# A change to a kernel

A Trainium2 kernel in raw Bass. Each change is traced through the code before it is run; then its result is given, and at the end why.

## The inputs

From the reference program:

~~~python
kernel_name = 'mk_prb_d1_jaxref_r4_e74d09'
~~~

The reference program's inputs, by name, type and shape:

~~~text
L0_attn_x: float32 [4, 2048, 256]
L0_attn_Wq: float32 [256, 256]
L0_attn_bq: float32 [256]
L0_attn_Wk: float32 [256, 256]
L0_attn_bk: float32 [256]
L0_attn_Wv: float32 [256, 256]
L0_attn_bv: float32 [256]
L0_attn_Wo: float32 [256, 256]
L0_attn_bo: float32 [256]
L0_ffn_k0: bool [512, 1024]
L0_ffn_k1: bool [1024, 1024]
L0_ffn_k2: bool [1024, 256]
L0_ffn_s0: float32 []
L0_ffn_s1: float32 []
L0_ffn_s2: float32 []
~~~

## The kernel

This version passes the check below. Parts that the changes do not touch are left out, as marked.

~~~python
from contextlib import ExitStack
import numpy as np
import concourse.bass as bass
from concourse import mybir
ALU = mybir.AluOpType
ACT = mybir.ActivationFunctionType
AX = mybir.AxisListType
F32 = mybir.dt.float32
F32R = mybir.dt.float32r
BF16 = mybir.dt.bfloat16
U8 = mybir.dt.uint8
I32 = mybir.dt.int32
P = 128
B, N, D, H = 4, 2048, 256, 16
DH = D // H
T = B * N
G = B * H
F = 1024
C = 512
NC = T // C
CB = N // C
TT = C // P
DT = D // P
FT = F // P
KT = N // P
PARTS = 2
AUG = 3 * DH
ROWS = AUG + PARTS
EPS = 1e-5
ADDED = 2
SCALE = 1.0 / float(np.sqrt(np.float32(D)))
SAFE = 40.0
THETA = 10000.0
HEADS = 4
PASSES = G // HEADS
STEPS = HEADS * KT
PBUF = 4
BANKS = 3
FFN_FROM = 2
PIECES = 4
ACT_TURN = 25
SPLIT_AT = 44
SUMS = 2 * FT
GROUPS = SUMS + TT
def turns(with_projection):
    tasks = [(n, m, 1.0) for n in range(FT) for m in range(2 * DT)]
    if with_projection:
        tasks += [(GROUPS + t, m, 2.0) for t in range(TT) for m in range(DT)]
    tasks += [(FT + n, m, 1.0) for n in range(FT) for m in range(2 * FT)]
    tasks += [(SUMS + t, m, 0.5) for t in range(TT) for m in range(2 * FT)]
    size = {n: max(m for k, m, _ in tasks if k == n) + 1 for n, _, _ in tasks}
    rate = sum(cost for _, _, cost in tasks) / STEPS
    by_step, ends, spent, at = [], [], 0.0, 0
    for s in range(STEPS + FFN_FROM):
        turn = []
        while at < len(tasks) and (spent < rate * (s + 1 - FFN_FROM) - 1e-6 or s == STEPS + FFN_FROM - 1):
            turn.append(tasks[at][:2])
            spent += tasks[at][2]
            at += 1
        by_step.append(turn)
        ends.append([n for n, m in turn if m == size[n] - 1])
    order = [n for end in ends for n in end]
    return by_step, ends, {n: k for k, n in enumerate(order)}
TURNS, ENDS, ORDER = zip(*(turns(p) for p in (False, True)))
def groups_before(i, projects):
    return (GROUPS + TT) * i - CB * TT if projects else GROUPS * i
def ahead(b, r, n):
    return (b, r + n) if r + n < CB else (b + 1, r + n - CB)
def exists(last_batch, r, n):
    return not last_batch or r + n < CB
def prepare(nc, a, w, scratch):
    ctx = ExitStack()
    with ctx:
        def sb(name, shape, dt):
            return ctx.enter_context(nc.sbuf_tensor(name, shape, dt))
        def sem(name):
            return ctx.enter_context(nc.semaphore(name))
        x_chunk = sb("x_chunk", [P, 2, TT, D], F32)
        stats = sb("stats", [P, 2, TT, 6], F32)
        mean2 = sb("mean2", [P, 2, TT], F32)
        diff = sb("diff", [P, 2, TT], F32)
        var = sb("var", [P, 2, TT], F32)
        eps = sb("eps", [P, 1], F32)
        minus_one = sb("minus_one", [P, 1], F32)
        std = sb("std", [P, 2, TT], F32)
        rstd = sb("rstd", [P, 2, TT], F32)
        shift_ln = sb("shift_ln", [P, 2, TT], F32)
        xn = sb("xn", [P, 2, TT, D], F32)
# ... lines 89 to 105 left out
        k0 = sb("k0", [P, 2 * DT, F], U8)
        k1 = sb("k1", [P, FT, F], U8)
        k2 = sb("k2", [P, FT, D], U8)
        d0 = sb("d0", [P, DT, F], BF16)
        s_in = sb("s_in", [P, 3], F32)
        sign = sb("sign", [P, 3], F32)
        size = sb("size", [P, 3], F32)
        sign2 = sb("sign2", [P, 3], F32)
        sign_n = sb("sign_n", [P, 3], F32)
# ... lines 115 to 124 left out
        ps_t = ctx.enter_context(nc.psum_tensor("ps_t", [P, DT, C], F32))
        ps_p = ctx.enter_context(nc.psum_tensor("ps_p", [P, 2, C], F32))
        ps_v = ctx.enter_context(nc.psum_tensor("ps_v", [P, TT, D], F32))
        ps_n = ctx.enter_context(nc.psum_tensor("ps_n", [P, 2, C], F32))
# ... lines 129 to 178 left out
        def _(sp):
            sp.dma_start(ident[:], a["ident"]).then_inc(ident_loaded, 16)
            for n, name in enumerate(("Wq", "Wk")):
                sp.dma_start(wqk[:, n], a[name].rearrange("(k p) n -> p k n", p=P)).then_inc(weights_loaded, 16)
            for n, name in enumerate(("bq", "bk")):
                sp.dma_start(bqk[:, n], a[name].rearrange("(m p) -> p m", p=P), allow_slow_non_contiguous=True).then_inc(weights_loaded, 16)
            sp.dma_start(per_head_f[:], a["per_head"]).then_inc(weights_loaded, 16)
            sp.dma_start(wv[:], a["Wv"].rearrange("(k p) n -> p k n", p=P)).then_inc(weights_loaded, 16)
            sp.dma_start(cos[:], a["cos"]).then_inc(tables_loaded, 16)
            sp.dma_start(sin[:], a["sin"]).then_inc(tables_loaded, 16)
            for n, name in enumerate(("s0", "s1", "s2")):
                sp.dma_start(s_in[:, n:n + 1], a[name].broadcast_to([P, 1])).then_inc(ffn_loaded, 16)
            sp.dma_start(k0[:], a["k0"].rearrange("(k p) n -> p k n", p=P)).then_inc(ffn_loaded, 16)
# ... lines 192 to 200 left out
            with sp.Fori(0, B) as b:
                for r in range(CB):
# ... lines 203 to 205 left out
                    for j in range(4):
# ... lines 207 to 210 left out
                        sp.wait_ge(parts_ready, 16 * b + (4 * r + j + 3))
                        sp.dma_start((q_out if j < DT else k_out)[b, j % DT, r], parts[:, j % 2].bitcast(F32)).then_inc(parts_stored[j % 2], 16)
            sp.wait_ge(fill_ready, 2)
            sp.dma_start(scratch["shift"][0], fill[:].bitcast(F32)).then_inc(fill_stored, 16)
# ... lines 215 to 223 left out
            def deviation(n, u):
                act.wait_ge(var_ready, n + 1)
                nc.scalar.activation(std[:, u], var[:, u], ACT.Sqrt, bias=eps[:, 0:1], scale=1.0 / D).then_inc(std_ready, 1)
            def normalise(b, r):
                u = r % 2
                act.wait_ge(ln_ready, 4 * b + (r + 1))
                act.wait_ge(xn_used, 4 * b + (r + 1))
                for t in range(TT):
                    last = nc.scalar.activation(xn[:, u, t], x_chunk[:, u, t], ACT.Identity,
                                                bias=shift_ln[:, u, t:t + 1], scale=rstd[:, u, t:t + 1])
                last.then_inc(xn_ready, 1)
            def load_x(b, r, then):
                u = r % 2
                act.wait_ge(xn_ready, 4 * b + (r + 1))
                act.dma_start(x_chunk[:, u], x_c[then[0], then[1]]).then_inc(chunk_loaded[u], 16)
            def transposed(b, r):
                u = r % 2
                act.wait_ge(xn_used, 4 * b + (r + 3))
                act.wait_ge(xnT_stored[u], 32 * b + 16 * (r // 2 + 1))
                nc.scalar.activation(xnT[:, u].rearrange("p k n -> p (k n)"), ps_t[:].rearrange("p k n -> p (k n)"),
                                     ACT.Copy).then_inc(xnT_ready, 1)
# ... lines 245 to 290 left out
        def _(pe):
            def turn(b, r):
                u = r % 2
                pe.wait_ge(xn_ready, 4 * b + (r + 1))
                for t in range(TT):
                    for k in range(DT):
                        last = nc.tensor.transpose(ps_t[:, k, t * P:(t + 1) * P], xn[:, u, t, k * P:(k + 1) * P], ident[:])
                last.then_inc(xn_used, 1)
# ... lines 299 to 329 left out
            pe.wait_ge(worst_ready, 1)
            nc.tensor.transpose(ps_t[0:1, 0, 0:P], worst[:], ident[:]).then_inc(worst_turned, 1)
            pe.wait_ge(bound_ready, 1)
            nc.tensor.matmul(ps_t[0:G, 1, 0:1], ones[:], bound[:], start=True, stop=True).then_inc(bound_spread, 1)
        @block.gpsimd
        def _(pool):
            pool.wait_ge(tables_loaded, 32)
            pool.sem_inc(turn_done, 8)
            with pool.Fori(0, B) as b:
                for r in range(CB):
                    for j in range(4):
# ... lines 341 to 343 left out
                        if j == ADDED + 1:
                            pool.wait_ge(turn_done, 16 * b + (n + 7))
                        nc.gpsimd.tensor_tensor(by_cos[:, j % 2], qk[:, n % 8], cos[:, at], ALU.mult).then_inc(turn_step, 1)
                        pool.wait_ge(swap_done, 16 * b + (n + 1))
                        nc.gpsimd.tensor_tensor(swapped[:, j % 2], swapped[:, j % 2], sin[:, at], ALU.mult).then_inc(turn_step, 1)
                        if j == ADDED:
                            continue
# ... lines 351 to 356 left out
        def _(dve):
            steps = [0]
            def done(ins, on=None):
                steps[0] += 1
                ins.then_inc(bound_step, 1)
                dve.wait_ge(bound_step, steps[0])
# ... lines 363 to 386 left out
            def factors(bb, rr):
                u, n = rr % 2, 4 * bb + rr
                dve.wait_ge(std_ready, n + 1)
                nc.vector.reciprocal(rstd[:, u], std[:, u]).then_inc(rstd_done, 1)
                dve.wait_ge(rstd_done, n + 1)
                nc.vector.scalar_tensor_tensor(out=shift_ln[:, u], in0=mean2[:, u], scalar=-0.5, in1=rstd[:, u],
                                               op0=ALU.mult, op1=ALU.mult).then_inc(ln_ready, 1)
# ... lines 394 to 396 left out
            nc.vector.tensor_copy(per_head[:], per_head_f[:]).then_inc(consts_ready, 1)
            def swap(b, n):
                dve.wait_ge(qk_ready, 16 * b + (n + 1))
                dve.wait_ge(turn_done, 16 * b + (n + 7))
                dve.sem_inc(swap_begun, 1)
                nc.vector.stream_shuffle(swapped[:, n % 2], qk[:, n % 8], [i ^ 1 for i in range(32)]).then_inc(swap_done, 1)
            def keep_norms(b, r):
                dve.wait_ge(norm_done, 4 * b + (r + 2))
                dve.wait_ge(norm_used, 4 * b + (r + 2))
                nc.vector.tensor_tensor(norms[:], norms[:], ps_n[:, r % 2], ALU.max).then_inc(norm_used, 1)
            def split(b, n):
                x, p = turned[:, n % 2], parts[:, n % 2]
                if n % 4 == ADDED:
                    dve.wait_ge(turn_done, 16 * b + (n + 8))
                    dve.wait_ge(turn_step, 32 * b + (2 * n + 2))
                    dve.wait_ge(parts_ready, 16 * b + (n + 1))
                    nc.vector.tensor_tensor(x, by_cos[:, n % 2], swapped[:, n % 2], ALU.add).then_inc(turn_done, 1)
                dve.wait_ge(turn_done, 16 * b + (n + 9))
                dve.wait_ge(parts_stored[n % 2], 128 * b + 16 * (n // 2 + 1))
                nc.vector.tensor_copy(p[:, 0], x).then_inc(split_step, 1)
                dve.wait_ge(split_step, 16 * b + (n + 1))
                nc.vector.tensor_tensor(p[:, 1], x, p[:, 0].bitcast(F32), ALU.subtract).then_inc(parts_ready, 1)
            def bound_scores():
                dve.wait_ge(worst_turned, 1)
                done(nc.vector.tensor_copy(worst_row[:], ps_t[0:1, 0, 0:P]))
                done(nc.vector.tensor_tensor(prod[:], worst_row[:, 0:P // 2], worst_row[:, P // 2:P], ALU.mult))
                nc.vector.tensor_reduce(bound2[:], prod[:], AX.X, ALU.max).then_inc(bound2_ready, 1)
                dve.wait_ge(bound2_ready, 1)
                nc.vector.tensor_scalar(w["loose"][:], bound2[:], (SAFE / SCALE) ** 2, 0.0, ALU.is_le, ALU.is_equal).then_inc(fill_ready, 1)
            def spread_bound():
                dve.wait_ge(bound_spread, 1)
                done(nc.vector.tensor_scalar(bcol[:], ps_t[0:G, 1, 0:1], -1.0, None, ALU.mult))
                nc.vector.tensor_scalar(fill[:], zero[:].bitcast(F32), bcol[:, 0:1], None, ALU.add).then_inc(fill_ready, 1)
            def batch(b, last_batch):
                for r in range(CB):
# ... lines 432 to 439 left out
                    if exists(last_batch, r, 2):
                        factors(*ahead(b, r, 2))
                    if not another:
                        keep_norms(b, r)
                        dve.wait_ge(norm_used, NC + 2)
                        nc.vector.tensor_reduce(worst[:], norms[:], AX.X, ALU.max).then_inc(worst_ready, 1)
                        split(b, n + 2)
                        bound_scores()
                    else:
                        split(b, n + 2)
                    if another:
                        keep_norms(b, r)
                        swap(b, n + 4)
                    split(b, n + 3)
                    if another:
                        swap(b, n + 5)
                    else:
                        spread_bound()
            sums(0, 1)
            swap(0, 0)
            factors(0, 1)
            swap(0, 1)
            dve.wait_ge(ffn_loaded, 16 * 6)
            nc.vector.tensor_tensor(d0[:], k0[:, 0:DT], k0[:, DT:2 * DT], ALU.subtract).then_inc(d0_ready, 1)
            done(nc.vector.tensor_scalar(sign2[:], s_in[:], 0.0, 2.0, ALU.is_ge, ALU.mult))
            done(nc.vector.tensor_scalar(sign[:], sign2[:], -1.0, None, ALU.add))
            done(nc.vector.tensor_tensor(size[:], s_in[:], sign[:], ALU.mult))
            done(nc.vector.tensor_scalar(sign2[:], sign[:], 2.0, None, ALU.mult))
            done(nc.vector.tensor_scalar(scale01[:], size[:, 0:1], size[:, 1:2], 8.0, ALU.mult, ALU.mult))
            done(nc.vector.tensor_tensor(w["scale"][:], scale01[:], s_in[:, 2:3], ALU.mult))
            nc.vector.tensor_scalar(sign_n[:], sign[:], -1.0, None, ALU.mult).then_inc(signs_ready, 1)
            with dve.Fori(0, B - 1) as b:
                batch(b, False)
            batch(B - 1, True)
def maxima(nc, w, scratch):
    ctx = ExitStack()
    with ctx:
        def sb(name, shape, dt):
            return ctx.enter_context(nc.sbuf_tensor(name, shape, dt))
        def sem(name):
            return ctx.enter_context(nc.semaphore(name))
# ... lines 481 to 484 left out
        ps = ctx.enter_context(nc.psum_tensor("ps_max", [P, 2, N], F32))
# ... lines 486 to 494 left out
        def _(sp):
            loose = sp.value_load(w["loose"][0:1, 0:1], min_val=0, max_val=1)
            with sp.If(loose > 0):
                with sp.Fori(0, G) as g:
# ... lines 499 to 505 left out
                    for n in range(PARTS):
                        sp.dma_start(shift_out[g, n], parts[:, n].bitcast(F32), allow_slow_non_contiguous=True).then_inc(shift_stored, 16)
                sp.wait_ge(shift_stored, 16 * PARTS * (G + 1))
        @block.tensor
        def _(pe):
            loose = pe.value_load(w["loose"][0:1, 0:1], min_val=0, max_val=1)
            with pe.If(loose > 0):
                pe.sem_inc(scores_ready, KT)
                with pe.Fori(0, G) as g:
                    pe.wait_ge(rows_loaded, 16 * 4 * g + 16 * 4)
                    for t in range(KT):
                        pe.wait_ge(scores_used, KT * g + (t + 1))
                        for c in range(CB):
                            last = nc.tensor.matmul(ps[:, t % 2, c * C:(c + 1) * C], q_rows[:, t * P:(t + 1) * P],
                                                    k_rows[:, c * C:(c + 1) * C], start=True, stop=True)
                        last.then_inc(scores_ready, 1)
                pe.wait_ge(scores_used, KT * G + 2)
        @block.vector
        def _(dve):
            loose = dve.value_load(w["loose"][0:1, 0:1], min_val=0, max_val=1)
            with dve.If(loose > 0):
                dve.sem_inc(scores_used, 2)
                dve.sem_inc(shift_stored, 16 * PARTS)
                with dve.Fori(0, G) as g:
                    for t in range(KT):
                        dve.wait_ge(scores_ready, KT * g + (KT + t + 1))
                        nc.vector.tensor_reduce(least[:, t:t + 1], ps[:, t % 2], AX.X, ALU.max, negate=True).then_inc(scores_used, 1)
                    dve.wait_ge(scores_used, KT * g + (KT + 2))
                    dve.wait_ge(shift_stored, 16 * PARTS * g + 16 * PARTS)
# ... lines 535 to 537 left out
GROUP_ROWS = P // 2
LOADS = 2 * (2 + 4)
def heads_of(scratch):
    return (scratch[name].rearrange("a (g d) n -> g a d n", d=DH) for name in ("k", "q"))
def load_rows(sp, scratch, g, q_rows, k_rows, loaded):
    k_head, q_head = heads_of(scratch)
    shift = scratch["shift"].rearrange("a g (h w n) -> g w a h n", w=2, n=C)
    q_half = scratch["q"].rearrange("a (g d) (h w n) -> g a w d h n", d=DH, w=2, n=C)
    for w in range(2):
        at = GROUP_ROWS * w
        sp.dma_start(k_rows[at:at + 2 * DH, :].bitcast(F32), k_head[g]).then_inc(loaded, 16)
        sp.dma_start(k_rows[at + 2 * DH:at + AUG, :].bitcast(F32), k_head[g, 0]).then_inc(loaded, 16)
        sp.dma_start(q_rows[at:at + DH].bitcast(F32), q_half[g, 0, w]).then_inc(loaded, 16)
        sp.dma_start(q_rows[at + DH:at + 2 * DH].bitcast(F32), q_half[g, 0, w]).then_inc(loaded, 16)
        sp.dma_start(q_rows[at + 2 * DH:at + AUG].bitcast(F32), q_half[g, 1, w]).then_inc(loaded, 16)
        sp.dma_start(q_rows[at + AUG:at + ROWS].bitcast(F32), shift[g, w]).then_inc(loaded, 16)
def attend(nc, a, w, scratch, out):
    ctx = ExitStack()
    with ctx:
        def sb(name, shape, dt):
            return ctx.enter_context(nc.sbuf_tensor(name, shape, dt))
        def sem(name):
            return ctx.enter_context(nc.semaphore(name))
# ... lines 561 to 565 left out
        sums = sb("sums", [P, 2, C], F32)
        xT = sb("xT", [P, DT, C], F32)
        xT_hi = sb("xT_hi", [P, DT, C], F32R)
        xT_lo = sb("xT_lo", [P, DT, C], F32R)
        h1_hi = sb("h1_hi", [P, FT, C], F32R)
        h1_lo = sb("h1_lo", [P, FT, C], F32R)
        h2_hi = sb("h2_hi", [P, FT, C], F32R)
        h2_lo = sb("h2_lo", [P, FT, C], F32R)
        rest = sb("rest_sum", [P, TT, D], F32)
        bo = sb("bo", [P, D], F32)
        wo = sb("wo", [P, DT, D], F32)
        bv = sb("bv", [P, DT], F32)
        headsT = sb("headsT", [P, DT, C], F32)
        y = sb("y", [P, TT, D], F32)
        bv_wide = y[:, 0].rearrange("p (k n) -> p k n", k=DT)
        last_headsT = probs[:, :, 0:DT * C].rearrange("p r (k n) -> p r k n", k=DT)
        last_y = probs[:, :, DT * C:DT * C + TT * D].rearrange("p r (t d) -> p r t d", t=TT)
        ps_s = ctx.enter_context(nc.psum_tensor("ps_s", [P, 2, 2, C], F32))
        ps_o = ctx.enter_context(nc.psum_tensor("ps_o", [P, C], F32))
        ps_f = ctx.enter_context(nc.psum_tensor("ps_f", [P, BANKS, C], F32))
        rows_loaded = [sem(f"rows_loaded{u}") for u in range(2)]
        v_loaded = [sem(f"v_loaded{u}") for u in range(2)]
        consts_loaded = sem("out_consts_loaded")
        xT_loaded = sem("xT_loaded")
        x_loaded = sem("x_loaded")
        y_loaded = sem("y_loaded")
        last_loaded = [sem(f"last_loaded{r}") for r in range(CB)]
        bv_spread = sem("bv_spread")
        bias_made = sem("bias_made")
        bias_ready = sem("bias_ready")
        rows_set = sem("rows_set")
        ones_set = sem("ones_set")
        turn_begun = sem("turn_begun")
        scores_ready = sem("scores_ready")
        probs_ready = sem("probs_ready")
        pv_done = sem("pv_done")
        raw_ready = sem("raw_ready")
        tail_begun = sem("tail_begun")
        sums_spread = sem("sums_spread")
        sums_inverted = sem("sums_inverted")
        heads_ready = sem("heads_ready")
        heads_stored = [sem(f"heads_stored{u}") for u in range(2)]
        xT_high = sem("xT_high")
        xT_split = sem("xT_split")
        group_done = sem("group_done")
        high_ready = sem("high_ready")
        group_used = sem("group_used")
        rest_ready = sem("rest_ready")
        rest_stored = sem("rest_stored")
        y_stored = sem("y_stored")
        last_done = sem("last_done")
        last_ready = sem("last_ready")
        v_src = scratch["v"]
        out_rows = scratch["heads"].rearrange("(g d) n -> g d n", d=DH)
        xT_src = scratch["xnT"].rearrange("(b r) (k p) n -> b r p k n", r=CB, p=P)
        x_src = a["x"].rearrange("b (r t p) d -> b r p t d", p=P, t=TT)
        rest_out = scratch["rest"].rearrange("(b r t p) d -> b r p t d", b=B, p=P, t=TT)
        heads_src = scratch["heads"].rearrange("(b k p) (r n) -> b r p k n", b=B, p=P, n=C)
        y_out = out.rearrange("b (r t p) d -> b r p t d", p=P, t=TT)
        block = ctx.enter_context(nc.Block())
        @block.sync
        def _(sp):
            def load_head(g, u):
                load_rows(sp, scratch, g, q_rows[:, u], k_rows[:, u], rows_loaded[u])
            def load_v(g, u):
                sp.dma_start(v_ones[:, u, :, 0:DH], v_src[g]).then_inc(v_loaded[u], 16)
            def store_head(i, j):
                u = j % 2
                sp.wait_ge(heads_ready, HEADS * i + (j + 1))
                for c in range(CB):
                    sp.dma_start(out_rows[HEADS * i + j, :, c * C:(c + 1) * C], heads[32 * c:32 * c + DH, u]).then_inc(heads_stored[u], 16)
            def one_pass(b, r, last):
                i = CB * b + r
                projects = not (type(b) is int and b == 0)
                sp.wait_ge(rest_stored, 16 * i + 16)
                sp.sem_inc(turn_begun, 1)
                sp.dma_start(rest[:], x_src[b, r]).then_inc(x_loaded, 16)
                if projects:
                    for u in range(2):
                        sp.wait_ge(heads_stored[u], 2 * 16 * CB * CB * b + 16 * CB)
                        sp.sem_inc(turn_begun, 1)
                    sp.wait_ge(y_stored, 16 * i - 16 * (CB - 1))
                    sp.sem_inc(turn_begun, 1)
                    sp.dma_start(headsT[:], heads_src[b - 1, r]).then_inc(y_loaded, 16)
                    sp.dma_start(y[:], rest_out[b - 1, r]).then_inc(y_loaded, 16)
                for j in range(HEADS):
                    u = j % 2
                    if not last or j < 2:
                        sp.wait_ge(scores_ready, 2 * STEPS * i + 2 * KT * (j + 1))
                        load_head(HEADS * i + (j + 2), u)
                        sp.wait_ge(pv_done, STEPS * i + (KT * (j + 1) + PBUF))
                        sp.sem_inc(turn_begun, 1)
                        load_v(HEADS * i + (j + 2), u)
                    if j == 1 and not last:
                        sp.wait_ge(xT_split, i + 1)
                        sp.sem_inc(turn_begun, 1)
                        sp.dma_start(xT[:], xT_src[b, r + 1] if r < CB - 1 else xT_src[b + 1, 0]).then_inc(xT_loaded, 16)
                    if j == 2 and projects:
                        sp.wait_ge(group_used, groups_before(i, True) + (ORDER[True][GROUPS + TT - 1] + 1 + BANKS))
                        sp.sem_inc(turn_begun, 1)
                        sp.dma_start(y_out[b - 1, r], y[:]).then_inc(y_stored, 16)
                    if j >= 1:
                        store_head(i, j - 1)
                sp.wait_ge(group_used, groups_before(i, projects) + (len(ORDER[projects]) + BANKS))
                sp.sem_inc(turn_begun, 1)
                sp.dma_start(rest_out[b, r], rest[:]).then_inc(rest_stored, 16)
                store_head(i, HEADS - 1)
            sp.wait_ge(rows_set, 1)
            load_head(0, 0)
            sp.dma_start(bo[:], a["bo"].rearrange("(o n) -> o n", o=1).broadcast_to([P, D])).then_inc(consts_loaded, 16)
            sp.dma_start(bv[:], a["bv"].rearrange("(k p) -> p k", p=P), allow_slow_non_contiguous=True).then_inc(consts_loaded, 16)
            sp.dma_start(wo[:], a["Wo"].rearrange("(k p) n -> p k n", p=P)).then_inc(consts_loaded, 16)
            load_v(0, 0)
            sp.dma_start(xT[:], xT_src[0, 0]).then_inc(xT_loaded, 16)
# ... lines 680 to 685 left out
            for r in range(CB):
                one_pass(0, r, False)
            with sp.Fori(1, B - 1) as b:
                for r in range(CB):
                    one_pass(b, r, False)
            for r in range(CB):
                one_pass(B - 1, r, r == CB - 1)
# ... lines 693 to 703 left out
        def _(act):
            def exponentials(i, s):
                for half in range(2):
                    act.wait_ge(scores_ready, 2 * STEPS * i + (2 * s + half + 1))
                    if half == 0:
                        act.wait_ge(pv_done, STEPS * i + (s + 1))
                    nc.scalar.activation(probs[:, s % PBUF, half * 2 * C:(half + 1) * 2 * C],
                                         ps_s[:, half].rearrange("p c n -> p (c n)"), ACT.Exp, scale=SCALE).then_inc(probs_ready, 1)
            for s in range(ACT_TURN):
                exponentials(0, s)
            with act.Fori(0, PASSES - 1) as i:
                for s in range(ACT_TURN, STEPS + ACT_TURN):
                    exponentials(i, s)
            for s in range(ACT_TURN, STEPS):
                exponentials(PASSES - 1, s)
        @block.tensor
        def _(pe):
            def scores(i, s, half):
                j, t = s // KT, s % KT
                u = j % 2
                if t == 0 and half == 0:
                    pe.wait_ge(rows_loaded[u], 16 * LOADS * 2 * i + 16 * LOADS * (j // 2 + 1))
                pe.wait_ge(probs_ready, 2 * STEPS * i + (2 * s + half + 1))
                for w in range(2):
                    rows = slice(GROUP_ROWS * w, GROUP_ROWS * w + ROWS)
                    last = nc.tensor.matmul(ps_s[:, half, w], k_rows[rows, u, t * P:(t + 1) * P],
                                            q_rows[rows, u, half], start=True, stop=True)
                last.then_inc(scores_ready, 1)
            def weigh(i, s):
                j, t = s // KT, s % KT
                u = j % 2
                if t == 0 and s == 0:
                    pe.wait_ge(ones_set, 1)
                if t == 0:
                    pe.wait_ge(v_loaded[u], 32 * i + 16 * (j // 2 + 1))
                    pe.wait_ge(raw_ready, HEADS * i + (j + 2))
                pe.wait_ge(probs_ready, 2 * STEPS * i + (2 * s + 4))
                for c in range(CB):
                    last = nc.tensor.matmul(ps_o[32 * c:32 * c + 2 * DH], v_ones[:, u, t], probs[:, s % PBUF, c * C:(c + 1) * C],
                                            start=(t == 0), stop=(t == KT - 1))
                last.then_inc(pv_done, 1)
            def beside(i, projects, n, m):
                k_th = ORDER[projects][n]
                before = groups_before(i, projects)
                bank = k_th % BANKS
                if m == 0:
                    pe.wait_ge(group_used, before + (k_th + 2 if k_th < BANKS - 1 else k_th + 1))
                    if n == 0:
                        pe.wait_ge(xT_split, i + 1)
                    if n == FT or n == SUMS:
                        pe.wait_ge(group_used, before + (ORDER[projects][n - 2] + 1 + BANKS))
                    if n == GROUPS:
                        pe.wait_ge(y_loaded, 32 * i - 32 * (CB - 1))
                if m == 2 * (FT - 1) and (n == FT or n == SUMS):
                    pe.wait_ge(group_used, before + (ORDER[projects][n - 1] + 1 + BANKS))
                if n < FT:
                    k, x, wt = m // 2, (xT_hi, xT_lo)[m % 2], w["w0"]
                    to, lhs, rhs, size = ps_f[:, bank], wt[:, k, n * P:(n + 1) * P], x[:, k], 2 * DT
                elif n < SUMS:
                    k, x, wt = m // 2, (h1_hi, h1_lo)[m % 2], w["w1"]
                    to, lhs, rhs, size = ps_f[:, bank], wt[:, k, (n - FT) * P:(n - FT + 1) * P], x[:, k], 2 * FT
                elif n < GROUPS:
                    k, x, t = m // 2, (h2_hi, h2_lo)[m % 2], n - SUMS
                    to, lhs, rhs, size = ps_f[:, bank, 0:D], x[:, k, t * P:(t + 1) * P], w["w2"][:, k], 2 * FT
                else:
                    t = n - GROUPS
                    to, lhs, rhs, size = ps_f[:, bank, 0:D], headsT[:, m, t * P:(t + 1) * P], wo[:, m], DT
                last = nc.tensor.matmul(to, lhs, rhs, start=(m == 0), stop=(m == size - 1))
                if m == size - 1:
                    last.then_inc(group_done, 1)
            def one_pass(i, projects, last=False):
                for s in range(FFN_FROM, STEPS + FFN_FROM, 2):
                    ahead_of = s < STEPS or not last
                    if ahead_of:
                        scores(i, s, 0)
                        scores(i, s, 1)
                    for n, m in TURNS[projects][s]:
                        beside(i, projects, n, m)
                    if ahead_of:
                        scores(i, s + 1, 0)
                    for n, m in TURNS[projects][s + 1]:
                        beside(i, projects, n, m)
                    if ahead_of:
                        scores(i, s + 1, 1)
                    weigh(i, s - 2)
                    weigh(i, s - 1)
            pe.sem_inc(pv_done, PBUF)
            for s in range(FFN_FROM):
                for half in range(2):
                    scores(0, s, half)
            pe.wait_ge(consts_loaded, 48)
            pe.wait_ge(bv_spread, 1)
            for k in range(DT):
                last = nc.tensor.matmul(ps_f[:, 0, 0:D], bv_wide[:, k], wo[:, k], start=(k == 0), stop=(k == DT - 1))
            last.then_inc(bias_made, 1)
            with pe.Fori(0, CB) as i:
                one_pass(i, False)
            with pe.Fori(CB, PASSES - 1) as i:
                one_pass(i, True)
            one_pass(PASSES - 1, True, last=True)
            pe.wait_ge(group_used, groups_before(PASSES, True) + BANKS)
            pe.wait_ge(raw_ready, G + 2)
            for r in range(CB):
                pe.wait_ge(last_loaded[r], 32)
                for t in range(TT):
                    if r > 0:
                        pe.wait_ge(last_ready, TT * (r - 1) + t + 1)
                    bank = (ps_f[:, t] if t < BANKS else ps_o)[:, 0:D]
                    for k in range(DT):
                        last = nc.tensor.matmul(bank, last_headsT[:, r, k, t * P:(t + 1) * P], wo[:, k], start=(k == 0), stop=(k == DT - 1))
                    last.then_inc(last_done, 1)
        @block.gpsimd
        def _(pool):
            nc.gpsimd.memset(v_ones[:, :, :, DH:2 * DH], 1.0).then_inc(ones_set, 1)
            pool.sem_inc(probs_ready, 2)
            pool.wait_ge(bias_ready, 1)
            def one_pass(i):
                for j in range(HEADS):
                    u = j % 2
                    if j == 0:
                        pool.wait_ge(x_loaded, 16 * i + 16)
                        for t in range(TT):
                            add = nc.gpsimd.tensor_tensor(rest[:, t], rest[:, t], bo[:], ALU.add)
                        add.then_inc(rest_ready, 1)
                    pool.wait_ge(sums_inverted, PIECES * HEADS * i + PIECES * (j + 1))
                    nc.gpsimd.tensor_tensor(heads[:, u], heads[:, u], sums[:, u], ALU.mult).then_inc(heads_ready, 1)
            with pool.Fori(0, PASSES) as i:
                one_pass(i)
        @block.vector
        def _(dve):
            def finish(i, j):
                u = j % 2
                dve.wait_ge(heads_stored[u], 32 * CB * i + 16 * CB * (j // 2 + 1))
                dve.wait_ge(pv_done, STEPS * i + (KT * (j + 1) + PBUF))
                nc.vector.tensor_copy(heads[:, u], ps_o[:]).then_inc(raw_ready, 1)
                dve.wait_ge(raw_ready, HEADS * i + (j + 3))
                dve.sem_inc(tail_begun, 1)
                nc.vector.stream_shuffle(sums[:, u], heads[:, u], [DH] * 32).then_inc(sums_spread, 1)
            def invert(i, j, piece):
                at = sums[:, j % 2, piece * (C // PIECES):(piece + 1) * (C // PIECES)]
                dve.wait_ge(sums_spread, HEADS * i + (j + 1))
                nc.vector.reciprocal(at, at).then_inc(sums_inverted, 1)
            def take(i, projects, n):
                k_th = ORDER[projects][n]
                bank = k_th % BANKS
                dve.wait_ge(group_done, groups_before(i, projects) + (k_th + 1))
                if n < SUMS:
                    hi, lo = ((h1_hi, h1_lo), (h2_hi, h2_lo))[n // FT]
                    hi, lo = hi[:, n % FT], lo[:, n % FT]
                    nc.vector.tensor_scalar(hi, ps_f[:, bank], 0.0, None, ALU.max).then_inc(high_ready, 1)
                    dve.wait_ge(high_ready, SUMS * i + (n + 1))
                    nc.vector.scalar_tensor_tensor(out=lo, in0=ps_f[:, bank], scalar=0.0, in1=hi.bitcast(F32),
                                                   op0=ALU.max, op1=ALU.subtract).then_inc(group_used, 1)
                elif n < GROUPS:
                    t = n - SUMS
                    if t == 0:
                        dve.wait_ge(rest_ready, i + 1)
                    nc.vector.scalar_tensor_tensor(out=rest[:, t], in0=ps_f[:, bank, 0:D], scalar=w["scale"][:, 0:1], in1=rest[:, t],
                                                   op0=ALU.mult, op1=ALU.add).then_inc(group_used, 1)
                else:
                    t = n - GROUPS
                    if t == 0:
                        dve.wait_ge(y_loaded, 32 * i - 32 * (CB - 1))
                    nc.vector.tensor_tensor(y[:, t], ps_f[:, bank, 0:D], y[:, t], ALU.add).then_inc(group_used, 1)
            def split(i):
                dve.wait_ge(xT_loaded, 16 * i + 16)
                nc.vector.tensor_copy(xT_hi[:], xT[:]).then_inc(xT_high, 1)
                dve.wait_ge(xT_high, i + 1)
                nc.vector.tensor_tensor(xT_lo[:], xT[:], xT_hi[:].bitcast(F32), ALU.subtract).then_inc(xT_split, 1)
            def one_pass(i, projects, last=False):
                for s in range(FFN_FROM, STEPS + FFN_FROM, 2):
                    for n in ENDS[projects][s] + ENDS[projects][s + 1]:
                        take(i, projects, n)
                    if s % KT == 0:
                        finish(i, s // KT - 1)
                    if s > KT and s % KT // 2 in range(1, PIECES + 1):
                        invert(i, s // KT - 1, s % KT // 2 - 1)
                    if s == SPLIT_AT and not last:
                        split(i + 1)
                for piece in range(PIECES):
                    invert(i, HEADS - 1, piece)
            nc.vector.memset(k_rows[:].bitcast(F32), 1.0).then_inc(rows_set, 1)
            dve.sem_inc(raw_ready, 2)
            dve.wait_ge(consts_loaded, 48)
            for k in range(DT):
                last = nc.vector.tensor_copy(bv_wide[:, k], bv[:, k:k + 1].broadcast_to([P, P]))
            last.then_inc(bv_spread, 1)
            split(0)
            dve.wait_ge(bias_made, 1)
            nc.vector.tensor_tensor(bo[:], bo[:], ps_f[:, 0, 0:D], ALU.add).then_inc(bias_ready, 1)
            dve.wait_ge(bias_ready, 1)
            dve.sem_inc(group_used, BANKS)
            with dve.Fori(0, CB) as i:
                one_pass(i, False)
            with dve.Fori(CB, PASSES - 1) as i:
                one_pass(i, True)
            one_pass(PASSES - 1, True, last=True)
            for r in range(CB):
                for t in range(TT):
                    bank = (ps_f[:, t] if t < BANKS else ps_o)[:, 0:D]
                    dve.wait_ge(last_done, TT * r + t + 1)
                    nc.vector.tensor_tensor(last_y[:, r, t], bank, last_y[:, r, t], ALU.add).then_inc(last_ready, 1)
def layer(nc, a, out):
    def dram(name, shape, dt):
        return nc.dram_tensor(name, shape, dt, kind="Internal").ap()
# ... lines 909 to 917 left out
    with ExitStack() as ctx:
        w = {
            "w0": ctx.enter_context(nc.sbuf_tensor("ffn_w0", [P, DT, F], F32R)),
            "w1": ctx.enter_context(nc.sbuf_tensor("ffn_w1", [P, FT, F], F32R)),
            "w2": ctx.enter_context(nc.sbuf_tensor("ffn_w2", [P, FT, D], F32R)),
            "scale": ctx.enter_context(nc.sbuf_tensor("ffn_scale", [P, 1], F32)),
            "loose": ctx.enter_context(nc.sbuf_tensor("loose", [1, 1], I32)),
# ... lines 925 to 928 left out
def tables():
    inv = np.float32(1.0) / np.float32(THETA) ** (np.arange(0, DH, 2, dtype=np.float32) / np.float32(DH))
    angle = np.arange(N, dtype=np.float32)[None, :] * np.repeat(inv.astype(np.float32), 2)[:, None]
    sign = np.where(np.arange(DH) % 2 == 0, np.float32(-1), np.float32(1))[:, None]
    cos = np.tile(np.cos(angle), (P // DH, 1)).astype(np.float32)
    sin = np.tile(np.sin(angle) * sign, (P // DH, 1)).astype(np.float32)
    same = (np.arange(P)[:, None] // DH == np.arange(32)[None, :] // (32 * DH // P)).astype(np.float32)
    return {"cos": cos, "sin": sin, "ident": np.eye(P, dtype=np.float32), "per_head": same}
INPUTS = {"x": "L0_attn_x", "Wq": "L0_attn_Wq", "bq": "L0_attn_bq", "Wk": "L0_attn_Wk", "bk": "L0_attn_bk", "Wv": "L0_attn_Wv",
          "bv": "L0_attn_bv", "Wo": "L0_attn_Wo", "bo": "L0_attn_bo", "k0": "L0_ffn_k0", "k1": "L0_ffn_k1", "k2": "L0_ffn_k2",
          "s0": "L0_ffn_s0", "s1": "L0_ffn_s1", "s2": "L0_ffn_s2"}
def kernel(**inputs):
    import concourse.bacc as bacc
    from concourse.bass_utils import run_bass_kernel_spmd
    nc = bacc.Bacc("TRN2", target_bir_lowering=False, num_devices=1)
    arrays, args = {}, {}
    for name, given in INPUTS.items():
# ... lines 946 to 951 left out
    for name, x in arrays.items():
        args[name[3:]] = nc.dram_tensor(name, x.shape, mybir.dt.from_np(x.dtype), kind="ExternalInput").ap()
    out = nc.dram_tensor("out_y", (B, N, D), F32, kind="ExternalOutput").ap()
    layer(nc, args, out)
    r = run_bass_kernel_spmd(nc, [arrays], core_ids=[0])
    return r.results[0]["out_y"]
~~~

## The check

Each version is built for the chip and then run in the instruction-level simulator with its race detector on. The run must end, and the outputs must be finite and agree with the reference within bounds. A version can fail by a data race, a semaphore race, a deadlock, NaN or inf, wrong values, a read of memory that it has not written, or a refusal by the build. The simulator fills memory that was never written with NaN and refuses most reads of bytes that still belong to an earlier tile. The race detector takes semaphore waits and drains, with what follows from them, as order. Queue order serves between TensorE's matmuls and transposes, except in the row-tile case below; on another engine it does not order a compute instruction's write after an earlier compute instruction's read, whatever the distance. It also counts as data races, when nothing orders them, two engines on one PSUM bank and 32-partition quadrant, reads included; two matmuls from different row tiles of one tiling mode into one bank and quadrant; and two Pool instructions in which different Q7 cores both read or both write the same 16 partitions, the cores being counted from each operand's start partition. A wait on an engine's compute instruction covers its earlier compute instructions. Most reads of SBUF or PSUM bytes last written under another tensor's name are refused, padding included.

## Change 1, to the kernel above

~~~diff
--- before.py
+++ after.py
@@ -42,26 +42,28 @@
 SPLIT_AT = 44
 SUMS = 2 * FT
 GROUPS = SUMS + TT
-def turns(with_projection):
-    tasks = [(n, m, 1.0) for n in range(FT) for m in range(2 * DT)]
-    if with_projection:
-        tasks += [(GROUPS + t, m, 2.0) for t in range(TT) for m in range(DT)]
-    tasks += [(FT + n, m, 1.0) for n in range(FT) for m in range(2 * FT)]
-    tasks += [(SUMS + t, m, 0.5) for t in range(TT) for m in range(2 * FT)]
-    size = {n: max(m for k, m, _ in tasks if k == n) + 1 for n, _, _ in tasks}
-    rate = sum(cost for _, _, cost in tasks) / STEPS
-    by_step, ends, spent, at = [], [], 0.0, 0
-    for s in range(STEPS + FFN_FROM):
-        turn = []
-        while at < len(tasks) and (spent < rate * (s + 1 - FFN_FROM) - 1e-6 or s == STEPS + FFN_FROM - 1):
-            turn.append(tasks[at][:2])
-            spent += tasks[at][2]
-            at += 1
-        by_step.append(turn)
-        ends.append([n for n, m in turn if m == size[n] - 1])
-    order = [n for end in ends for n in end]
-    return by_step, ends, {n: k for k, n in enumerate(order)}
-TURNS, ENDS, ORDER = zip(*(turns(p) for p in (False, True)))
+FIRST, PROJECT, SECOND, THIRD = range(4)
+def pairs(layer):
+    return {FIRST: FT // 2, PROJECT: TT // 2, SECOND: FT // 2, THIRD: TT // 2}[layer]
+def number(layer, pair, side):
+    return {FIRST: 0, PROJECT: GROUPS, SECOND: FT, THIRD: SUMS}[layer] + 2 * pair + side
+VISITS = {FIRST: [4, 4], PROJECT: [4, 0], SECOND: [4, 2, 4, 3, 3, 3, 4, 2, 4, 3], THIRD: [7, 4, 5, 5, 7, 4]}
+def cycles(with_projection):
+    visits, ends, order = [], [], []
+    for layer in (FIRST, PROJECT, SECOND, THIRD):
+        for pair in range(pairs(layer)):
+            at = 0
+            for count in VISITS[layer]:
+                present = layer != PROJECT or with_projection
+                visits.append([(layer, pair, at + m) for m in range(count)] if present else [])
+                at += count
+            ends += [[] for _ in VISITS[layer][::2]]
+            if layer != PROJECT or with_projection:
+                ends[-1] = [number(layer, pair, side) for side in range(2)]
+                order += ends[-1]
+    assert len(ends) == STEPS // 2
+    return visits, ends, {n: k for k, n in enumerate(order)}
+TURNS, ENDS, ORDER = zip(*(cycles(p) for p in (False, True)))
 def groups_before(i, projects):
     return (GROUPS + TT) * i - CB * TT if projects else GROUPS * i
 def ahead(b, r, n):
@@ -742,55 +744,66 @@
                     last = nc.tensor.matmul(ps_o[32 * c:32 * c + 2 * DH], v_ones[:, u, t], probs[:, s % PBUF, c * C:(c + 1) * C],
                                             start=(t == 0), stop=(t == KT - 1))
                 last.then_inc(pv_done, 1)
-            def beside(i, projects, n, m):
-                k_th = ORDER[projects][n]
+            def beside(i, projects, layer, pair, m):
+                first = ORDER[projects][number(layer, pair, 0)]
                 before = groups_before(i, projects)
-                bank = k_th % BANKS
+                banks = (first % BANKS, (first + 1) % BANKS)
                 if m == 0:
-                    pe.wait_ge(group_used, before + (k_th + 2 if k_th < BANKS - 1 else k_th + 1))
-                    if n == 0:
+                    pe.wait_ge(group_used, before + (first + 3 if first == 0 else first + 2))
+                    if layer == FIRST and pair == 0:
                         pe.wait_ge(xT_split, i + 1)
-                    if n == FT or n == SUMS:
-                        pe.wait_ge(group_used, before + (ORDER[projects][n - 2] + 1 + BANKS))
-                    if n == GROUPS:
+                    if layer == PROJECT and pair == 0:
                         pe.wait_ge(y_loaded, 32 * i - 32 * (CB - 1))
-                if m == 2 * (FT - 1) and (n == FT or n == SUMS):
-                    pe.wait_ge(group_used, before + (ORDER[projects][n - 1] + 1 + BANKS))
-                if n < FT:
-                    k, x, wt = m // 2, (xT_hi, xT_lo)[m % 2], w["w0"]
-                    to, lhs, rhs, size = ps_f[:, bank], wt[:, k, n * P:(n + 1) * P], x[:, k], 2 * DT
-                elif n < SUMS:
-                    k, x, wt = m // 2, (h1_hi, h1_lo)[m % 2], w["w1"]
-                    to, lhs, rhs, size = ps_f[:, bank], wt[:, k, (n - FT) * P:(n - FT + 1) * P], x[:, k], 2 * FT
-                elif n < GROUPS:
-                    k, x, t = m // 2, (h2_hi, h2_lo)[m % 2], n - SUMS
-                    to, lhs, rhs, size = ps_f[:, bank, 0:D], x[:, k, t * P:(t + 1) * P], w["w2"][:, k], 2 * FT
-                else:
-                    t = n - GROUPS
-                    to, lhs, rhs, size = ps_f[:, bank, 0:D], headsT[:, m, t * P:(t + 1) * P], wo[:, m], DT
-                last = nc.tensor.matmul(to, lhs, rhs, start=(m == 0), stop=(m == size - 1))
-                if m == size - 1:
-                    last.then_inc(group_done, 1)
+                if pair == 0 and layer in (SECOND, THIRD) and m in (0, 2 * (FT - 2)):
+                    sums_of = (FIRST, SECOND)[layer == THIRD]
+                    needed = FT // 2 - 1 if m else FT // 2 - 2
+                    pe.wait_ge(group_used, before + (ORDER[projects][number(sums_of, needed, 1)] + 1 + BANKS))
+                if layer == PROJECT:
+                    side, k = m // DT, m % DT
+                    t = 2 * pair + side
+                    last = nc.tensor.matmul(ps_f[:, banks[side], 0:D], headsT[:, k, t * P:(t + 1) * P], wo[:, k],
+                                            start=(k == 0), stop=(k == DT - 1))
+                    if k == DT - 1:
+                        last.then_inc(group_done, 1)
+                    return
+                size = 2 * (DT if layer == FIRST else FT)
+                phase, part = m // size, m % size
+                k, low = part // 2, part % 2
+                for w in range(2):
+                    side = (w + phase) % 2
+                    rows = slice(GROUP_ROWS * w, GROUP_ROWS * (w + 1))
+                    n = 2 * pair + side
+                    if layer == FIRST:
+                        to, lhs, rhs = ps_f[:, banks[side]], w0[rows, k, n * P:(n + 1) * P], (xT_hi, xT_lo)[low][rows, k]
+                    elif layer == SECOND:
+                        to, lhs, rhs = ps_f[:, banks[side]], w1[rows, k, n * P:(n + 1) * P], (h1_hi, h1_lo)[low][rows, k]
+                    else:
+                        to, lhs, rhs = ps_f[:, banks[side], 0:D], (h2_hi, h2_lo)[low][rows, k, n * P:(n + 1) * P], w2[rows, k]
+                    last = nc.tensor.matmul(to, lhs, rhs, start=(m == 0), stop=(m == 2 * size - 1))
+                    if m == 2 * size - 1:
+                        last.then_inc(group_done, 1)
             def one_pass(i, projects, last=False):
-                for s in range(FFN_FROM, STEPS + FFN_FROM, 2):
-                    ahead_of = s < STEPS or not last
-                    if ahead_of:
+                for c in range(STEPS // 2):
+                    s = FFN_FROM + 2 * c
+                    more = s < STEPS or not last
+                    if more:
                         scores(i, s, 0)
                         scores(i, s, 1)
-                    for n, m in TURNS[projects][s]:
-                        beside(i, projects, n, m)
-                    if ahead_of:
+                    for layer, pair, m in TURNS[projects][2 * c]:
+                        beside(i, projects, layer, pair, m)
+                    if more:
                         scores(i, s + 1, 0)
-                    for n, m in TURNS[projects][s + 1]:
-                        beside(i, projects, n, m)
-                    if ahead_of:
+                    for layer, pair, m in TURNS[projects][2 * c + 1]:
+                        beside(i, projects, layer, pair, m)
+                    if more:
                         scores(i, s + 1, 1)
                     weigh(i, s - 2)
                     weigh(i, s - 1)
+            w0, w1, w2 = w["w0"], w["w1"], w["w2"]
             pe.sem_inc(pv_done, PBUF)
             for s in range(FFN_FROM):
-                for half in range(2):
-                    scores(0, s, half)
+                scores(0, s, 0)
+                scores(0, s, 1)
             pe.wait_ge(consts_loaded, 48)
             pe.wait_ge(bv_spread, 1)
             for k in range(DT):
@@ -846,7 +859,7 @@
             def take(i, projects, n):
                 k_th = ORDER[projects][n]
                 bank = k_th % BANKS
-                dve.wait_ge(group_done, groups_before(i, projects) + (k_th + 1))
+                dve.wait_ge(group_done, groups_before(i, projects) + (k_th + 1 if n >= GROUPS else k_th + 2 - k_th % 2))
                 if n < SUMS:
                     hi, lo = ((h1_hi, h1_lo), (h2_hi, h2_lo))[n // FT]
                     hi, lo = hi[:, n % FT], lo[:, n % FT]
@@ -871,8 +884,9 @@
                 dve.wait_ge(xT_high, i + 1)
                 nc.vector.tensor_tensor(xT_lo[:], xT[:], xT_hi[:].bitcast(F32), ALU.subtract).then_inc(xT_split, 1)
             def one_pass(i, projects, last=False):
-                for s in range(FFN_FROM, STEPS + FFN_FROM, 2):
-                    for n in ENDS[projects][s] + ENDS[projects][s + 1]:
+                for c in range(STEPS // 2):
+                    s = FFN_FROM + 2 * c
+                    for n in ENDS[projects][c]:
                         take(i, projects, n)
                     if s % KT == 0:
                         finish(i, s // KT - 1)
~~~

### Trace

1. The diff, hunk by hunk.
- Hunk 1: `turns` is replaced by `cycles`; `TURNS` now holds 64 visits of `(layer, pair, m)`, `ENDS` 32 cycles, `ORDER` the group ranks.
- Hunk 2: `beside` handles two groups at once, on `ps_f` banks `first % BANKS` and `(first + 1) % BANKS`, with 64-row matmuls on `rows`. The waits on `group_used`, `xT_split`, `y_loaded` and the increments of `group_done` change. `one_pass` loops over `c`; `w0, w1, w2` are new names.
- Hunk 3: the wait on `group_done` in `take` is rounded up to the pair.
- Hunk 4: the vector `one_pass` takes `ENDS[projects][c]`.

2. Counts in `cycles`. Do the tables fill the loops? Pairs are 4, 2, 4, 2. Visits: 4·2 + 2·2 + 4·10 + 2·6 = 64 = `STEPS`. Ends: 4·1 + 2·1 + 4·5 + 2·3 = 32, so the assert holds. The visit sums are FIRST 8 = `2 * size` with size 4, PROJECT 4 = 2 sides × `DT`, SECOND 32 and THIRD 32 = `2 * size` with size 16. Every pair covers an even number of visits, so it ends in the cycle that `ends[-1]` marks. `ORDER` has 20 or 24 entries, in the old order FIRST, PROJECT, SECOND, THIRD, so the sync engine's `ORDER[True][GROUPS + TT - 1]` (11) and `len(ORDER[projects])` keep their values.

3. Names and operands. The loop `for w in range(2)` makes `w` local to `beside`, which no longer reads the dictionary; `w0, w1, w2 = w["w0"], ...` runs in the enclosing function before the first `one_pass`. Operands `w0[rows, k, ...]` and `xT_hi[rows, k]` both start at partition 0 or 64, are F32R, and give 128 output partitions by 512 or 256 columns, within one bank. The passing `scores` uses F32R-backed row slices from the same two start partitions; here K is 64, exactly one half of the array. No new buffer is read and no space is added.

4. Arithmetic of a pair. FIRST, pair 0, `first = 0`, banks (0, 1), groups n = 0 and 1:
- m = 0..3, phase 0: w = 0 sends rows 0–63 to bank 0, w = 1 sends rows 64–127 to bank 1.
- m = 4..7, phase 1: w = 0 sends rows 0–63 to bank 1, w = 1 sends rows 64–127 to bank 0.
Each bank gets both row halves for every k and both of high and low. `start=(m == 0)` falls on the first write of each bank, and the banks differ, so neither start clears the other's written-bits. In intent the sums are complete.

5. Waits on `group_used`. The vector engine seeds it with `BANKS` = 3, so the value before + k + 1 means groups up to rank k − 3 are taken. A pair at `first` needs ranks first − 3 and first − 2 taken: `first + 2`. For first = 2 (banks 2, 0) the wait is before + 4, rank 0 taken; bank 2 is covered by the wait at first = 0. For first = 0 the wait before + 3 means all groups of the previous pass are taken, which is needed because 20 groups do not keep the bank rotation. For first = 18 (banks 0, 1) the wait before + 20 covers ranks 15 and 16. Rank 17 may still be read from bank 2, which this pair leaves alone. No write meets a vector read on the same bank.

6. Input waits. SECOND pair 0, m = 0 waits `ORDER[number(FIRST, 2, 1)] + 1 + BANKS`: group 5 taken, so h1 tiles 0..5 exist. At m = 12, k = 6, the wait covers group 7. THIRD does the same on h2 with groups 13 and 15. Overwriting h1 in the next pass follows that pass's `group_done`, which follows all earlier matmuls. These close at the quoted waits.

7. `group_done`. At the last m both matmuls increment, so a pair adds 2. `take` for rank 0 waits before + 2, rank 1 waits 1 + 2 − 1 = before + 2, rank 19 waits before + 20. In phase 1 the w = 0 matmul ends side 1 and the w = 1 matmul side 0, so waiting for both is required and done. PROJECT increments per side in rank order and waits `k_th + 1`. All increments come from TensorE in program order.

8. Deadlock? The vector engine takes a pair in the cycle where TensorE ends it. TensorE in cycle c waits only for takes of earlier cycles: the pair at `first` needs rank first − 2, ended in an earlier cycle. `finish` at cycle c needs `pv_done` from the `weigh` of cycle c, and TensorE's `raw_ready` wait comes in the next cycle. `y_loaded` moves to cycle 4 and depends on earlier passes only. No cycle appears.

9. Row tiles and banks at the phase change. Issue order for FIRST pair 0 in cycle 0:
- m = 3: rows 0–63 to bank 0, then rows 64–127 to bank 1;
- `scores(i, s + 1, 0)`, with `pe.wait_ge(probs_ready, ...)` and two matmuls into `ps_s`;
- m = 4: rows 0–63 to bank 1, then rows 64–127 to bank 0.
So bank 0 is written by the row tile at 0 (m = 0..3) and then by the row tile at 64 (m = 4..7), on all four quadrants, in the same 64-row tiling mode. The Trainium skill, page "PSUM — Partial Sum Buffer", states that different row tiles may not reach one bank at once and that software must synchronise them. The check gives queue order no weight across row tiles. Does a semaphore wait order m = 4 after m = 3?

10. The wait between them. The visit lists put each phase change at a visit border ([4, 4]; 4+2+4+3+3 = 16; 7+4+5 = 16), always before an odd visit, so `scores(i, s + 1, 0)` stands between. Its wait is `probs_ready >= 128 i + 2(s + 1) + 1`; for i = 0, s = 2 this is 7. The pool seeds 2, so five activations must be done: index 4, the exponential of step 2, half 0. That activation waited `scores_ready >= 5`, incremented by `scores(0, 2, 0)`, and `pv_done >= 3`, met by the seed of 4. `scores(0, 2, 0)` was issued before m = 0. The chain therefore covers TensorE work only up to a point before the phase 0 matmuls.

11. Other waits. At m = 4 `beside` has none: its waits sit at m == 0 and at m = 12 of SECOND and THIRD. Phase 0 matmuls increment no semaphore. The two `scores` matmuls between are 50-row tiles at partitions 0 and 64, not a drain. For a middle trip, SECOND pair 0 changes phase at m = 16 inside one cycle, with the same single wait tracing back to `scores(i, s, 0)` of that cycle. Nothing orders the phase 0 write of bank 0 before the phase 1 write from the other row tile.

12. Remaining places. Across pairs, a bank's next writer waits on `group_used`, which follows `group_done`, so that reuse is ordered. In the last cycle of the last pass the scores are skipped, but the THIRD phase change lies earlier, in cycle 30. The sync lines 680–685 and 693–703 are left out and play no part here.

13. Weighing. Counts, operands, values and the cross-engine waits hold. The one fault is the pair of unordered matmuls from different row tiles into one `ps_f` bank and quadrant, met on every schedule at FIRST pair 0, m = 4, in the first pass. The forecast is a data race there, reported on `ps_f`.

Verdict before the run: it fails with a data race (chance of passing: 17 in 100).

### Result

The version failed with a data race.

~~~text
PsumBankConflict: PSUM bank conflict (core 0): PE WRITE(ps_f) and the earlier PE WRITE(ps_f) both use PSUM bank 6, partitions 0-31, and nothing orders them: the earlier instruction is PE instruction #472 and engine PE is only synchronized with PE instructions through #462. PSUM collision: two Tensor Engine matmuls from different row tiles (stationary operands at SBUF partitions 64 and 0, tiling mode 64x128) write the same PSUM bank quadrant (partitions 0-127 and 0-127) without ordering. The PE array runs different row tiles of one tiling mode concurrently; on trn2 this is NRT error 1004 (PSUM_COLLISION) at 4 or more fp32 columns per matmul and silently wrong sums at 1-2 columns.
Prior Instruction I-5318 :  PE Matmult out=[dt.float32@ps_f_set+512:[[1536, 128], [1, 512]]] in=[dt.float32r@xT_lo_set+66048:[[1024, 64], [1, 512]], dt.float32r@ffn_w0_set+132224:[[2048, 64], [1, 128]]] start_tensor_calc=False stop_tensor_calc=False tile_size=(64, 128) tile_position=(64, 0) 
Current Instruction I-5324 :  PE Matmult out=[dt.float32@ps_f_set+512:[[1536, 128], [1, 512]]] in=[dt.float32r@xT_hi_set:[[1024, 64], [1, 512]], dt.float32r@ffn_w0_set+128:[[2048, 64], [1, 128]]] start_tensor_calc=False stop_tensor_calc=False tile_size=(64, 128) tile_position=(0, 0) 
~~~

## Trying a fix

Step 11 of the trace found this fault: I-5318 is the phase 0 `xT_lo` matmul at partition 64, I-5324 the phase 1 `xT_hi` matmul at partition 0, both for `banks[1]`, PSUM bank 6. Synchronization stops at #462, before #472; a completion wait must separate the phases.

~~~diff
--- before.py
+++ after.py
@@ -611,4 +611,5 @@
         xT_split = sem("xT_split")
         group_done = sem("group_done")
+        phase_done = sem("phase_done")
         high_ready = sem("high_ready")
         group_used = sem("group_used")
@@ -770,4 +771,6 @@
                 phase, part = m // size, m % size
                 k, low = part // 2, part % 2
+                if m == size:
+                    pe.wait_ge(phase_done, (GROUPS // 2) * i + (number(layer, pair, 0) // 2 + 1))
                 for w in range(2):
                     side = (w + phase) % 2
@@ -783,4 +786,6 @@
                     if m == 2 * size - 1:
                         last.then_inc(group_done, 1)
+                if m == size - 1:
+                    last.then_inc(phase_done, 1)
             def one_pass(i, projects, last=False):
                 for c in range(STEPS // 2):
~~~

The last phase 0 matmul increments `phase_done`, and its wait covers both row tiles before either bank changes tile. FIRST, SECOND and THIRD contribute 4 + 4 + 2 = 10 increments per pass, which is `GROUPS // 2`, projected or not. Each wait needs only work already issued, and later increments follow it, so neither deadlock nor semaphore race appears. The remaining risk is one more semaphore or a second fault that the early stop hid. Chance of passing: 88 in 100.

The patched version passed the check.

The run confirms that a completion wait at `m == size` is enough order for this check and that the first stop hid no second fault; the patched version was not run on a chip. The patch cures the fault and keeps the paired 64-row tiles. It gives up the overlap of a pair's phase 1 with the end of its phase 0. The same lines mend the swaps of FIRST, SECOND and THIRD; PROJECT has none.

## Why change 1 failed

The Trainium skill, page "PSUM — Partial Sum Buffer", gives the rule: different row tiles may not reach one bank at once, and software must synchronise them. Before the change, whole 128-row matmuls wrote `ps_f`, so no bank passed from one row tile to another and queue order served.

A chip would be harmed where the writes overlap: that page reports error 1004 at 4 or more fp32 columns, and these write 512 (chip not run).

The trace in hindsight. Steps 9 to 11 decided it: the swap of row tiles at m = 4, and a `probs_ready` wait that leads back only to work issued before m = 0. The trace followed bank 0 of `ps_f`; the message reports its bank 1, whose conflicting write step 9 also lists and which is issued first.

Step 8 says that `y_loaded` moves to cycle 4. The old tables already put that wait in the fifth trip of the loop, at s = 11, which is the second visit of cycle 4. The change moves it only to the first visit of that cycle, and the step's conclusion stands. Step 3's "F32R-backed row slices" for `scores` rested on left-out declarations; the runs show that the new F32R 64-row operands were built. The pass of the patched version bears out the counts and waits of steps 2 and 5 to 8 under this check.

To carry over. When matmuls from different row tiles of one tiling mode write the same PSUM bank and 32-partition quadrant, in one accumulation or not, queue order does not serve. Look for a drain, or for a TensorE wait before the later write that follows, directly or through other engines, from the completion of the earlier tile's matmul or of a TensorE matmul or transpose issued after it. A wait that merely stands between them counts only if its chain leads back to that earlier matmul or a later one.
